# Four attention and MLP blocks over eight sequences of 128 tokens

A Trainium2 kernel in raw Bass, and a series of changes to it. Each change is traced through the code, then its result is given.

Loop `A` runs blocks L0 and L1, the loops named `B1` and `B2` run the wide-head attention of L2 but for its first and last pair of heads, and loop `C` runs the MLP of L2 and then L3; in `A` and `C` a turn handles two streams of two batches each. `say` attaches a semaphore increment to an instruction and records event names, and `wait` makes an engine wait for the latest `say` of each event it names. `block` projects stream 0 unless `started` is true, then calls `attention`, where `staged` issues `scores`, `softmax`, `turn`, `weigh`, `divide`, `features` and `project` of successive units at fixed lags and first runs any callback that `at` holds for the step. Projections of stream 1 rotate through the PSUM banks 4 to 7 (`UPPER`) and fill a bank under its event `bank k drained`; `scores` owns banks 0 to 3, `turn` banks 4 and 5, `weigh` bank 6, `features` and `project` bank 7. With `n_src` 1 there are 8 units and stream 1 starts at unit 4; with `n_src` 2 there are 16 and it starts at unit 8.

## The inputs

The reference program's inputs, by name, type and shape:

~~~text
x: float32 [8, 128, 256]
ctx_2048: float32 [8, 128, 256]
mask_BxS2_bf1: bool [8, 128]
mask_BxS2_ik0: int32 [8, 128]
mask_1x1xSxS2_fc1: float32 [1, 1, 128, 128]
mask_Bx1xSxS2_ff1: float32 [8, 1, 128, 128]
L0_xattn_ln1_w: float32 [256]
L0_xattn_ln1_b: float32 [256]
L0_xattn_q_w: float32 [256, 256]
L0_xattn_q_b: float32 [256]
L0_xattn_k_w: float32 [256, 256]
L0_xattn_k_b: float32 [256]
L0_xattn_v_w: float32 [256, 256]
L0_xattn_v_b: float32 [256]
L0_xattn_cproj_w: float32 [256, 256]
L0_xattn_cproj_b: float32 [256]
L0_xattn_ln2_w: float32 [256]
L0_xattn_ln2_b: float32 [256]
L0_xattn_fc_w: float32 [256, 1024]
L0_xattn_fc_b: float32 [1024]
L0_xattn_proj_w: float32 [1024, 256]
L0_xattn_proj_b: float32 [256]
L1_xattn_q_w: float32 [256, 256]
L1_xattn_q_b: float32 [256]
L1_xattn_kv_w: float32 [256, 512]
L1_xattn_kv_b: float32 [512]
L1_xattn_out_w: float32 [256, 256]
L1_xattn_out_b: float32 [256]
L1_xattn_postnorm_w: float32 [256]
L1_xattn_mlp_w1: float32 [256, 1024]
L1_xattn_mlp_b1: float32 [1024]
L1_xattn_mlp_w2: float32 [1024, 256]
L1_xattn_mlp_b2: float32 [256]
L2_xattn_ln1_scale: float32 [256]
L2_xattn_ln1_offset: float32 [256]
L2_xattn_wq1: float32 [256, 2048]
L2_xattn_bq1: float32 [2048]
L2_xattn_wk1: float32 [256, 2048]
L2_xattn_bk1: float32 [2048]
L2_xattn_wv1: float32 [256, 2048]
L2_xattn_bv1: float32 [2048]
L2_xattn_wo1: float32 [2048, 256]
L2_xattn_bo1: float32 [256]
L2_xattn_bias_k1: float32 [1, 1, 16, 128]
L2_xattn_bias_v1: float32 [1, 1, 16, 128]
L2_xattn_ln2_scale: float32 [256]
L2_xattn_ln2_offset: float32 [256]
L2_xattn_wq2: float32 [256, 2048]
L2_xattn_bq2: float32 [2048]
L2_xattn_wk2: float32 [256, 2048]
L2_xattn_bk2: float32 [2048]
L2_xattn_wv2: float32 [256, 2048]
L2_xattn_bv2: float32 [2048]
L2_xattn_wo2: float32 [2048, 256]
L2_xattn_bo2: float32 [256]
L2_xattn_bias_k2: float32 [1, 1, 16, 128]
L2_xattn_bias_v2: float32 [1, 1, 16, 128]
L2_xattn_ln_mlp_scale: float32 [256]
L2_xattn_ln_mlp_offset: float32 [256]
L2_xattn_w_fc1: float32 [256, 1024]
L2_xattn_b_fc1: float32 [1024]
L2_xattn_w_fc2: float32 [1024, 256]
L2_xattn_b_fc2: float32 [256]
L3_xattn_ln1_s: float32 [256]
L3_xattn_ln1_b: float32 [256]
L3_xattn_w_qkv: float32 [256, 768]
L3_xattn_b_qkv: float32 [768]
L3_xattn_w_ao: float32 [256, 256]
L3_xattn_b_ao: float32 [256]
L3_xattn_ln2_s: float32 [256]
L3_xattn_ln2_b: float32 [256]
L3_xattn_w_q: float32 [256, 256]
L3_xattn_b_q: float32 [256]
L3_xattn_w_kv: float32 [256, 512]
L3_xattn_b_kv: float32 [512]
L3_xattn_w_co: float32 [256, 256]
L3_xattn_b_co: float32 [256]
L3_xattn_ln3_s: float32 [256]
L3_xattn_ln3_b: float32 [256]
L3_xattn_w1: float32 [256, 1024]
L3_xattn_b1: float32 [1024]
L3_xattn_w2: float32 [1024, 256]
L3_xattn_b2: float32 [256]
~~~

## The kernel

This version passes the check below. Parts that the changes do not touch are left out, as marked.

~~~python
import numpy as np
import concourse.bass as bass
from concourse import mybir
from concourse.alu_op_type import AluOpType as ALU
from contextlib import ExitStack, contextmanager
F32 = mybir.dt.float32
F32R = mybir.dt.float32r
ACT = mybir.ActivationFunctionType
AX = mybir.AxisListType
P = 128
B, S, D = 8, 128, 256
H, HD = 16, 16
HK = 128
F = 1024
G = 4
NG = B // G
NS = 2
SB = G // NS
T = SB * S
C = D // P
FC = F // P
HC = P // HD
BANK = 512
BIG = 3.4028234663852886e38
COLS = [("L0_ln1_w", 2), ("L0_ln1_b", 2), ("L0_q_b", 2), ("L0_k_b", 2), ("L0_v_b", 2), ("L0_ln2_w", 2),
# ... lines 26 to 32 left out
NCOL = sum(n for _, n in COLS)
ROWS = ["L0_cproj_b", "L0_proj_b", "L1_out_b", "L1_mlp_b2", "L2_bo1", "L2_bo2", "L2_b_fc2", "L3_b_ao", "L3_b_co",
        "L3_b2"]
WEIGHTS_A = [("L0_q_w", D, D), ("L0_k_w", D, D), ("L0_v_w", D, D), ("L0_cproj_w", D, D), ("L0_fc_w", D, F), ("L0_proj_w", F, D),
             ("L1_q_w", D, D), ("L1_k_w", D, D), ("L1_v_w", D, D), ("L1_out_w", D, D), ("L1_mlp_w1", D, F), ("L1_mlp_w2", F, D)]
WEIGHTS_C = [("L2_w_fc1", D, F), ("L2_w_fc2", F, D), ("L3_w_qkv", D, 3 * D), ("L3_w_ao", D, D), ("L3_w_q", D, D),
             ("L3_w_kv", D, 2 * D), ("L3_w_co", D, D), ("L3_w1", D, F), ("L3_w2", F, D)]
WEIGHT_COLS = sum(k // P * n for _, k, n in WEIGHTS_A)
assert WEIGHT_COLS == sum(k // P * n for _, k, n in WEIGHTS_C)
class Counter:
    def __init__(self, sem, base):
        self.sem, self.base, self.here = sem, base, 0
class Program:
# ... lines 46 to 54 left out
    def counter(self, name):
        if name not in self.counters:
            sem = self.ctx.enter_context(self.nc.semaphore(f"s_{name}"))
            seed = self.plan.get("seed", {}).get(name, 0)
            if seed:
                self.nc.sync.sem_inc(sem, seed)
            self.counters[name] = Counter(sem, seed)
        return self.counters[name]
    def say(self, name, instr, *events):
        c = self.counter(name)
        by = 1 if name in self.engines else 16
        instr.then_inc(c.sem, by)
        c.here += by
        for event in events:
            self.said[event] = (name, c.here, 0)
            self.found["events"].add(event)
        return instr
    def wait(self, engine, *events):
        most = {}
        for event in events:
            if event not in self.said:
                assert self.turn is None or event not in self.plan.get("events", ()), event
                continue
            name, value, back = self.said[event]
            value -= back * self.step.get(name, 0)
            most[name] = max(most.get(name, value), value)
        for name, value in most.items():
            if self.reached.get((engine, name), value - 1) >= value:
                continue
            self.reached[engine, name] = value
            c = self.counters[name]
            at = c.base + value
            if self.turn is not None and self.step.get(name, 0):
                at = self.turn * self.step[name] + at
            self.engines[engine].wait_ge(c.sem, at)
            if engine == "SP":
                self.wait_ahead(engine)
    def wait_ahead(self, engine):
        if self.turn is None:
            return
        if engine not in self.idle:
            self.idle[engine] = self.ctx.enter_context(self.nc.semaphore(f"idle_{engine}"))
        self.engines[engine].sem_inc(self.idle[engine], 1)
# ... lines 98 to 111 left out
    def loop(self, name, turns, but=()):
# ... lines 113 to 122 left out
        self.found[name] = {"step": step, "said": {e: (n, v) for e, (n, v, b) in self.said.items() if not b and n not in but}}
        for n, v in step.items():
            self.found["seed"][n] = max(self.found["seed"].get(n, 0), v)
            self.counters[n].base += (turns - 1) * v
        self.turn, self.step, self.reached = None, {}, {}
        self.said = {e: (n, v, 0) for e, (n, v, b) in self.said.items() if not b}
def staged(n, stages, at=None):
    for t in range(n + max(lag for lag, _ in stages)):
        if at and t in at:
            at[t]()
        for lag, stage in stages:
            if 0 <= t - lag < n:
                stage(t - lag)
def build(nc, ins, out, plan):
    with ExitStack() as ctx:
# ... lines 138 to 140 left out
        def sb(name, shape, where=ctx, dtype=F32):
            return where.enter_context(nc.sbuf_tensor(name, shape, dtype))
        psum = ctx.enter_context(nc.psum_tensor("psum", [P, 8, BANK], F32))
        def bank(k):
            return psum[:, k, :]
# ... lines 146 to 148 left out
        col_rows = sb("col_rows", [P, 2, P])
        rows = sb("rows", [P, len(ROWS), D])
        half = sb("half", [P, SB])
        weights = sb("weights", [P, WEIGHT_COLS])
        x_all = sb("x_all", [P, B, D])
        ctxT_all = sb("ctxT_all", [P, C, B * S])
        hT_all = sb("hT_all", [P, C, B * S])
        col, at = {}, 0
        for name, n in COLS:
            col[name] = cols[:, at:at + n]
            at += n
        def row(name):
            return rows[:, ROWS.index(name), :]
# ... lines 162 to 165 left out
        def place_weights(table):
            at = 0
            for name, k, n in table:
                w[name] = weights[:, at:at + k // P * n].rearrange("p (c n) -> p c n", n=n)
                at += k // P * n
        pool.memset(half[:, :], -0.5)
        say("POOL", pool.memset(ident[:, :], 0.0), "ident cleared")
# ... lines 173 to 186 left out
            say("PE", pe.transpose(bank(1)[:, k * P:k * P + n], col_rows[0:n, k, :], ident[0:n, 0:n]), "cols turned")
        wait("DVE", "cols turned")
        say("DVE", dve.tensor_copy(cols[:, :], bank(1)[:, 0:NCOL]), "cols made", "bank 1 drained")
        wait("DVE", "cols made")
        scale16 = float(1.0 / np.sqrt(np.float32(HD)))
        scaleK = float(1.0 / np.sqrt(np.float32(HK)))
        scale_of = {"L0_q_b": scale16, "L1_q_b": 1.0 / HD, "L3_b_q": scale16, "L2_bq1": scaleK, "L2_bq2": scaleK}
        for name, scale in scale_of.items():
            dve.tensor_scalar(col[name], col[name], scale, None, ALU.mult)
        dve.tensor_scalar(col["L3_b_qkv"][:, 0:C], col["L3_b_qkv"][:, 0:C], scale16, None, ALU.mult)
        for j in "12":
            say("DVE", dve.tensor_tensor(col["L2_bk" + j], col["L2_bk" + j], col["L2_bias_k" + j], ALU.subtract), "cols made")
        lin = {"bank": 0, "engine": 0}
        def next_bank(of):
            lin["bank"] += 1
            return of[lin["bank"] % len(of)]
        def next_engine():
            lin["engine"] += 1
            return ("ACT", "DVE")[lin["engine"] % 2]
        ALL = tuple(range(8))
        UPPER = (4, 5, 6, 7)
        LOWER = (0, 1, 2, 3)
        def affine(e, dst, src, scale, bias, *events):
            if e == "ACT":
                i = act.activation(dst, src, ACT.Identity, bias=0.0 if bias is None else bias,
                                   scale=1.0 if scale is None else scale)
            elif bias is None:
                i = dve.tensor_scalar(dst, src, 1.0 if scale is None else scale, None, ALU.mult)
            elif scale is None:
                i = dve.tensor_scalar(dst, src, bias, None, ALU.add)
            else:
                i = dve.tensor_scalar(dst, src, scale, bias, ALU.mult, ALU.add)
            say(e, i, *events)
        def norm(tag, x, batches, xn, st, rms=False):
            eps = 1e-6 if rms else 1e-5
            lo, hi = batches[0], batches[-1] + 1
            mean = st["mv"][:, lo:hi, 0]
            var = st["mv"][:, lo:hi, 1]
            wait("DVE", tag + "x ready")
            for b in batches:
                say("DVE", dve.bn_stats(st["bn"][:, 6 * b:6 * b + 6], x[:, b, :]), tag + "stats")
            wait("DVE", tag + "stats", tag + "ve read")
            p.wait_ahead("DVE")
            for b in batches:
                say("DVE", dve.bn_aggr(st["mv"][:, b, :], st["bn"][:, 6 * b:6 * b + 6]), tag + "moments")
            wait("DVE", tag + "moments")
            if rms:
                say("DVE", dve.tensor_tensor(st["ve"][:, lo:hi], mean, mean, ALU.mult), tag + "mean squared")
                wait("DVE", tag + "mean squared")
                say("DVE", dve.scalar_tensor_tensor(out=st["ve"][:, lo:hi], in0=st["ve"][:, lo:hi], scalar=eps, in1=var,
                                                    op0=ALU.add, op1=ALU.add), tag + "ve")
            else:
                say("DVE", dve.tensor_scalar(st["ve"][:, lo:hi], var, eps, None, ALU.add), tag + "ve")
            wait("POOL", tag + "ve")
            say("POOL", pool.tensor_tensor(st["rstd"][:, lo:hi], st["ve"][:, lo:hi], half[:, 0:hi - lo], ALU.pow),
                tag + "rstd", tag + "ve read")
            wait("DVE", tag + "rstd", tag + "xn turned")
            for b in batches:
                if rms:
                    i = dve.tensor_scalar(xn[:, b, :], x[:, b, :], st["rstd"][:, b:b + 1], None, ALU.mult)
                else:
                    i = dve.tensor_scalar(xn[:, b, :], x[:, b, :], st["mv"][:, b, 0:1], st["rstd"][:, b:b + 1],
                                          ALU.subtract, ALU.mult)
                say("DVE", i, tag + "xn ready", tag + "x normed")
        def to_features(src, ready, turned, dst, dst_ready, dst_free, scale=None, bias=None, banks=ALL, engine=None):
            k = next_bank(banks)
            wait("PE", ready, f"bank {k} drained")
            for c in range(C):
                for b in range(SB):
                    i = pe.transpose(bank(k)[:, (c * SB + b) * P:(c * SB + b + 1) * P], src[:, b, c * P:(c + 1) * P], ident[:, :])
            say("PE", i, f"bank {k} filled", turned)
            e = engine or next_engine()
            wait(e, f"bank {k} filled", *dst_free)
            for c in range(C):
                affine(e, dst[:, c, :], bank(k)[:, c * T:(c + 1) * T], None if scale is None else scale[:, c:c + 1],
                       None if bias is None else bias[:, c:c + 1], dst_ready, f"bank {k} drained")
        def linear_features(wt, src, ready, used, outs, drain, banks=ALL):
            for m in outs[::2]:
                k = next_bank(banks)
# ... lines 266 to 271 left out
                drain(m, k)
        def linear_tokens(wt, src, ready, used, banks=ALL):
            k = next_bank(banks)
            wait("PE", ready, f"bank {k} drained")
# ... lines 276 to 281 left out
        class Stream:
            def __init__(self, t, where, n_src):
                def b(name, shape):
                    return sb(t + name, shape, where)
# ... lines 286 to 297 left out
            def fetch(self, turn, k):
                t = self.t
                wait("ACT", t + "x stored", t + "x copied", t + "x normed", t + "x turned", t + "cT used")
                p.wait_ahead("ACT")
                say("ACT", act.copy(self.x[:, :, :], x_all[:, bass.ds(turn * G + k * SB, SB), :]), t + "x ready")
                say("ACT", act.copy(self.cT[:, :, :], ctxT_all[:, :, bass.ds(turn * G * S + k * T, T)]), t + "cT ready")
            def norm(self, x=None, batches=range(SB), rms=False):
                norm(self.t, self.x if x is None else x, list(batches), self.xn, self.st, rms)
            def normed_features(self, scale, bias, banks=ALL):
                t = self.t
                to_features(self.xn, t + "xn ready", t + "xn turned", self.hT, t + "hT ready", [t + "hT used"], scale, bias, banks)
            def residual(self, name):
                t = self.t
                wait("POOL", t + "x ready", t + "xb used", t + "x normed")
                say("POOL", pool.tensor_tensor(self.xb[:, :, :], self.x[:, :, :],
                                               row(name).unsqueeze(1).to_broadcast([P, SB, D]), ALU.add), t + "xb ready", t + "x copied")
            def queries(self, wt, bias, scale, banks=ALL):
                t = self.t
                def drain(m, k):
                    wait("DVE", f"bank {k} filled", t + "qT spread 0", t + "qT spread 1")
                    for n in range(2):
                        affine("DVE", self.qT[:, n, :], bank(k)[:, n * T:(n + 1) * T], scale, bias[:, n:n + 1],
                               t + "qT ready", f"bank {k} drained")
                    self.spread()
                linear_features(wt, self.hT, t + "hT ready", t + "hT used", range(C), drain, banks)
            def spread(self):
# ... lines 324 to 328 left out
                say("POOL", pool.tensor_tensor(self.qm[:, 1, :, :], self.qT[:, 1:2, :].to_broadcast([P, HC, T]),
                                               of_head[:, :].unsqueeze(2).to_broadcast([P, HC, T]), ALU.mult),
                    t + "qm 1 ready", t + "qT spread 1")
            def keys(self, wt, bias, src, ready, used, s, banks=ALL):
                t = self.t
                def drain(m, k):
                    wait("ACT", f"bank {k} filled", t + "kT used")
                    for n in range(2):
                        affine("ACT", self.kT[:, n, s, :], bank(k)[:, n * T:(n + 1) * T], None, bias[:, n:n + 1], t + f"kT {s} ready",
                               f"bank {k} drained")
                linear_features(wt, src, ready, used, range(C), drain, banks)
            def values(self, wt, src, ready, used, s, banks=ALL):
                t = self.t
                k = linear_tokens(wt, src, ready, used, banks)
                wait("ACT", f"bank {k} filled", t + "vaug used")
                affine("ACT", self.vaug[:, s, :, :, 0:HD].rearrange("p b h d -> p (b h) d"),
                       bank(k).rearrange("p (g d) -> p g d", d=HD), None, None, t + "vaug ready", f"bank {k} drained")
            def mlp_up(self, w1, b1, func, outs=range(FC), banks=ALL):
                t = self.t
                def drain(m, k):
                    wait("ACT", f"bank {k} filled", t + "aT used", t + "qm used")
                    for n in range(2):
                        say("ACT", act.activation(self.aT[:, m + n, :], bank(k)[:, n * T:(n + 1) * T], func,
                                                  bias=b1[:, m + n:m + n + 1]), t + "aT ready", f"bank {k} drained")
                linear_features(w1, self.hT, t + "hT ready", t + "hT used", outs, drain, banks)
# ... lines 354 to 365 left out
        def attention(streams, sh, n_src, mask_stage, v_bias, w_out, into_xb, after, at):
            per = 8 // n_src
            nk = n_src * S
            n_batch = H // per
            units = [(s, b, k * per // HC, k * per % HC, k % 2) for s in streams for b in range(SB) for k in range(n_batch)]
            def drained(r):
                return f"bank {2 * r} drained", f"bank {2 * r + 1} drained"
            def scores(u):
                s, b, c, h0, r = units[u]
                wait("PE", s.t + f"qm {c} ready", *(s.t + f"kT {n} ready" for n in range(n_src)), *drained(r))
                both = psum[:, 2 * r:2 * r + 2, :].rearrange("p g k -> p (g k)")
                for n in range(per):
                    i = pe.matmul(both[:, n * nk:(n + 1) * nk], s.qm[:, c, h0 + n, b * S:(b + 1) * S],
                                  s.kT[:, c, 0:n_src, b * S:(b + 1) * S], start=True, stop=True)
                say("PE", i, f"banks {r} scored", s.t + "qm used", s.t + "kT used")
            def softmax(u):
                s, b, _, _, r = units[u]
                v = u % len(sh["tiles"])
                tile = sh["tiles"][v]
                tv = tile[:, :].rearrange("p (h k) -> p h k", k=nk)
# ... lines 386 to 396 left out
            def turn(u):
                v = u % len(sh["tiles"])
                for n in range(2):
                    wait("PE", f"tile {v} exp", f"bank {4 + n} drained")
# ... lines 401 to 404 left out
                    say("ACT", act.copy(sh["PT"][:, u % 2, n, :], bank(4 + n)), f"PT {u % 2} {n} ready", f"bank {4 + n} drained")
            def weigh(u):
                s, b, c, h0, _ = units[u]
                if u % n_batch == 0:
                    wait("PE", "bank 6 drained")
# ... lines 410 to 416 left out
                say("PE", i, "bank 6 filled", f"PT {u % 2} used", s.t + "vaug used")
            def last(stage):
                return lambda u: stage(*units[u][0:2]) if u % n_batch == n_batch - 1 else None
            def divide(s, b):
                t = s.t
                ov = bank(6)[:, 0:H * 17].rearrange("p (h d) -> p h d", d=17)
                wait("DVE", "bank 6 filled", t + "on turned")
                say("DVE", dve.reciprocal(s.rec[:, :].unsqueeze(2), ov[:, :, 16:17]), t + "rec")
                wait("DVE", t + "rec")
                say("DVE", dve.tensor_tensor(s.on[:, :].rearrange("p (h d) -> p h d", d=HD), ov[:, :, 0:HD],
                                             s.rec[:, :].unsqueeze(2).to_broadcast([P, H, HD]), ALU.mult), t + "on ready", "bank 6 drained")
            def features(s, b):
                t = s.t
                wait("PE", t + "on ready", "bank 7 drained")
                for c in range(C):
                    i = pe.transpose(bank(7)[:, c * P:(c + 1) * P], s.on[:, c * P:(c + 1) * P], ident[:, :])
                say("PE", i, "bank 7 filled", t + "on turned")
                wait("DVE", "bank 7 filled", t + f"OT {b} used")
                for c in range(C):
                    affine("DVE", s.OT[:, b, c, :], bank(7)[:, c * P:(c + 1) * P], None, v_bias[:, c:c + 1], t + f"OT {b} ready", "bank 7 drained")
            def project(s, b):
                t = s.t
                wait("PE", t + f"OT {b} ready", "bank 7 drained")
                for c in range(C):
                    i = pe.matmul(bank(7)[:, 0:D], s.OT[:, b, c, :], w_out[:, c, :], start=c == 0, stop=c == C - 1)
                say("PE", i, "bank 7 filled", t + f"OT {b} used")
                wait("DVE", "bank 7 filled", t + "xb ready", *([] if into_xb else [t + "x copied", t + "x turned"]))
                say("DVE", dve.tensor_tensor((s.xb if into_xb else s.x)[:, b, :], bank(7)[:, 0:D], s.xb[:, b, :], ALU.add),
                    t + "x ready", t + "xb used", "bank 7 drained")
                after(s, b)
            staged(len(units), [(2, turn), (0, scores), (0, softmax), (3, weigh), (3, last(divide)), (4, last(features)),
                                (5, last(project))], at)
        def shared_buffers(where, t):
            return {"tiles": [sb(f"{t}tile{k}", [P, 2 * BANK], where) for k in range(3)],
                    "PT": sb(t + "PT", [P, 2, 2, BANK], where), "max": sb(t + "max", [P, 2, 8], where)}
        def block(streams, sh, project_in, n_src, mask_stage, v_bias, w_out, row_out, into_xb, rms, meanwhile, started=False):
            for s in streams[1:] if started else streams:
                s.residual(row_out)
            if not started:
                project_in(streams[0], ALL)
            n_units = NS * SB * 2 * n_src
            at = {2: lambda: project_in(streams[1], UPPER)}
            at.update({n_units + (2 if n_src == 1 else 0) + k: f for k, f in enumerate(meanwhile)})
            attention(streams, sh, n_src, mask_stage, v_bias, w_out, into_xb,
                      lambda s, b: s.norm(s.xb if into_xb else s.x, [b], rms), at)
        class MLP:
            def __init__(self, streams, scale_bias, w1, b1, func, w2, row_out, after=lambda s: None, loaded=()):
                self.streams, self.scale_bias, self.up, self.w2 = streams, scale_bias, (w1, b1, func), w2
                self.row_out, self.after, self.loaded = row_out, after, loaded
            def begin(self, banks=LOWER):
                wait("PE", *self.loaded)
                first = self.streams[0]
                first.residual(self.row_out)
                first.normed_features(*self.scale_bias, banks)
            def meanwhile(self):
                first = self.streams[0]
                return [self.begin] + [lambda outs=outs: first.mlp_up(*self.up, outs, LOWER) for outs in (range(FC // 2), range(FC // 2, FC))]
            def rest(self):
                first, second = self.streams
                second.residual(self.row_out)
                second.normed_features(*self.scale_bias)
                first.mlp_down(self.w2)
                self.after(first)
                second.mlp_up(*self.up)
                second.mlp_down(self.w2)
                self.after(second)
            def all(self):
                self.begin(ALL)
                self.streams[0].mlp_up(*self.up)
                self.rest()
        raw = {f"{n}{k}": sb(f"raw {n}{k}", [P, C, HK]) for n in "qk" for k in range(2)}
        raw["v"], raw["o"] = sb("raw v", [P, C, 2 * HK]), sb("raw o", [P, 2, D])
        def load_qk_weights(j, k, head):
            for n in "qk":
                wait("SP", f"w{n}{k} cut")
                say(f"dma_w{n}{k}", sp.dma_start(raw[f"{n}{k}"][:, :, :], ins[f"w{n}{j}"].rearrange("(c p) n -> p c n", p=P)[:, :, bass.ds(head * HK, HK)]),
                    f"w{n}{k} loaded")
        def load_first(j):
            load_qk_weights(j, 1, 0)
        with ExitStack() as scope:
            streams = [Stream(f"A{k} ", scope, 2) for k in range(NS)]
            sh = shared_buffers(scope, "A ")
            m0 = sb("m0", [P, B, S], scope)
# ... lines 500 to 506 left out
            late, done = ("L0 attention weights", "L0 MLP weights", "L1 weights"), 0
            for counter, n in zip(late, (4, 6, len(WEIGHTS_A))):
                until = sum(k // P * cols_ for _, k, cols_ in WEIGHTS_A[:n])
                say(counter, sp.dma_start(weights[:, done:until], ins["weights_a"][:, done:until]), counter)
# ... lines 511 to 517 left out
                to_features(ctx_raw[:, n * SB:(n + 1) * SB, :], "ctx loaded", "ctx turned", ctxT_all[:, :, n * T:(n + 1) * T], "ctxT ready", [])
            say("POOL", pool.memset(m1[:, :, 1, :], 0.0), "m1 cleared")
            wait("DVE", "key masks loaded")
            dve.tensor_scalar(m0[:, :, :].rearrange("p b s -> p (b s)"), m0_raw, 0.0, -BIG, ALU.is_equal, ALU.mult)
            say("DVE", dve.tensor_scalar(m1[:, :, 0, :], m1_raw.rearrange("p (b s) -> p b s", b=B), 0.0, -BIG, ALU.is_equal,
                                         ALU.mult), "masks made")
            load_first(1)
            with p.loop("A", NG, but=late + ("dma_wq1", "dma_wk1")) as turn:
                for k, s in enumerate(streams):
                    s.fetch(turn, k)
                    s.norm()
                def key_mask(mask, n):
                    def stage(s, b, sc, tv, per, nk, v, drained):
                        i = turn * G + streams.index(s) * SB + b
                        mb = mask[:, bass.ds(i, 1), :].to_broadcast([P, per, nk])
                        say("DVE", dve.tensor_tensor(tv, sc, mb, ALU.add), f"tile {v} masked", *drained)
                    return stage
                def project_in0(s, banks):
                    t = s.t
                    wait("PE", "L0 attention weights")
                    s.normed_features(col["L0_ln1_w"], col["L0_ln1_b"], banks)
                    s.queries(w["L0_q_w"], col["L0_q_b"], scale16, banks)
                    s.keys(w["L0_k_w"], col["L0_k_b"], s.cT, t + "cT ready", t + "cT used", 0, banks)
                    s.values(w["L0_v_w"], s.cT, t + "cT ready", t + "cT used", 0, banks)
                mlp = MLP(streams, (col["L0_ln2_w"], col["L0_ln2_b"]), w["L0_fc_w"], col["L0_fc_b"], ACT.Gelu_apprx_tanh,
                          w["L0_proj_w"], "L0_proj_b", loaded=("L0 MLP weights",))
                block(streams, sh, project_in0, 1, key_mask(m0, 1), col["L0_v_b"], w["L0_cproj_w"], "L0_cproj_b", False, False,
                      mlp.meanwhile())
                mlp.rest()
                def project_in1(s, banks):
                    t = s.t
                    wait("PE", "L1 weights")
                    to_features(s.x, t + "x ready", t + "x turned", s.hT, t + "hT ready", [t + "hT used"], banks=banks)
                    s.queries(w["L1_q_w"], col["L1_q_b"], 1.0 / HD, banks)
                    for n, (src, name) in enumerate(((s.cT, "cT"), (s.hT, "hT"))):
                        s.keys(w["L1_k_w"], col["L1_k_b"], src, f"{t}{name} ready", f"{t}{name} used", n, banks)
                        s.values(w["L1_v_w"], src, f"{t}{name} ready", f"{t}{name} used", n, banks)
                mlp = MLP(streams, (col["L1_postnorm_w"], None), w["L1_mlp_w1"], col["L1_mlp_b1"], ACT.Gelu_apprx_tanh,
                          w["L1_mlp_w2"], "L1_mlp_b2", lambda s: s.norm())
                block(streams, sh, project_in1, 2, key_mask(m1[:, :, :, :].rearrange("p b n s -> p b (n s)"), 2), col["L1_v_b"],
                      w["L1_out_w"], "L1_out_b", True, True, mlp.meanwhile())
                mlp.rest()
                for k, s in enumerate(streams):
                    t = s.t
                    to_features(s.xn, t + "xn ready", t + "xn turned", hT_all[:, :, bass.ds(turn * G * S + k * T, T)], t + "hT_all", [],
                                col["L2_ln1_scale"], col["L2_ln1_offset"], engine="DVE")
                    wait("POOL", t + "x ready")
                    p.wait_ahead("POOL")
                    say("POOL", pool.tensor_tensor(x_all[:, bass.ds(turn * G + k * SB, SB), :], s.x[:, :, :],
                                                   row("L2_bo1").unsqueeze(1).to_broadcast([P, SB, D]), ALU.add), t + "x stored")
        p.everyone()
        place_weights(WEIGHTS_C)
        with ExitStack() as scope:
            NP_ = H // 2
            PIECE = WEIGHT_COLS // (NP_ - 2)
            def b2(name, shape):
                return sb(f"B {name}", shape, scope)
            def parts(name, shape):
                return [sb(f"B {name} {part}", shape, scope, F32R) for part in ("hi", "lo")]
            PASSES = ((0, 0), (0, 1), (1, 0))
            cut = {n: parts(n, [P, 2, t.shape[-1]]) for n, t in raw.items()}
            hT, cT = parts("hT", [P, C, B * S]), parts("cT", [P, C, B * S])
            qT = [b2(f"qT{k}", [P, B * S]) for k in range(2)]
# ... lines 581 to 583 left out
            PT = b2("PT", [P, 2, 2, BANK])
            OT = [parts(f"OT{k}", [P, B * S]) for k in range(2)]
# ... lines 586 to 592 left out
            def cut_all(src, dst, name):
                for c in range(C):
                    say("ACT", act.copy(dst[0][:, c, :], src[:, c, :]), f"{name} hi")
                    wait("DVE", f"{name} hi")
                    say("DVE", dve.tensor_tensor(dst[1][:, c, :], src[:, c, :], dst[0][:, c, :], ALU.subtract), f"{name} cut")
            def cut_weights(n):
                wait("POOL", f"w{n} loaded", f"{n} projected")
                p.wait_ahead("POOL")
                say("POOL", pool.tensor_copy(cut[n][0][:, :, :], raw[n][:, :, :]), f"w{n} hi")
                wait("POOL", f"w{n} hi")
                say("POOL", pool.tensor_tensor(cut[n][1][:, :, :], raw[n][:, :, :], cut[n][0][:, :, :], ALU.subtract), f"w{n} cut")
            def cross_attention(j):
                def load_qk_biases(k, head):
                    wait("POOL", f"q {k} ready", f"k {k} ready")
                    p.wait_ahead("POOL")
                    pool.tensor_copy(bcol[:, k, 0:1], col[f"L2_bq{j}"][:, bass.ds(head, 1)])
                    say("POOL", pool.tensor_copy(bcol[:, k, 1:2], col[f"L2_bk{j}"][:, bass.ds(head, 1)]), f"bias {k} ready")
                def load_v(turn):
                    wait("SP", "wv cut")
                    say("dma_wv", sp.dma_start(raw["v"][:, :, :], ins[f"wv{j}"].rearrange("(c p) n -> p c n", p=P)[:, :, bass.ds(turn * 2 * HK, 2 * HK)]),
                        "wv loaded")
                def load_o(turn):
                    wait("SP", "wo cut")
                    say("dma_wo", sp.dma_start(raw["o"][:, :, :], ins[f"wo{j}"].rearrange("(h p) n -> p h n", p=P)[:, bass.ds(turn * 2, 2), :]),
                        "wo loaded")
                def load_bias_v(turn):
                    wait("POOL", "OT 0 ready", "OT 1 ready")
                    p.wait_ahead("POOL")
                    say("POOL", pool.tensor_copy(bvcol[:, :], col[f"L2_bias_v{j}"][:, bass.ds(turn * 2, 2)]), "bias_v ready")
# ... lines 622 to 635 left out
                def values(n, turn, b_):
                    wait("PE", "wv cut", f"bank {b_} drained")
                    for k in range(2):
                        for c in range(C):
                            for cp, wp in PASSES:
                                i = pe.matmul(bank(b_)[:, k * 2 * HK:(k + 1) * 2 * HK], cT[cp][:, c, (2 * n + k) * S:(2 * n + k + 1) * S],
                                              cut["v"][wp][:, c, :], start=(c, cp, wp) == (0, 0, 0), stop=c == C - 1 and cp == 1)
                    say("PE", i, f"bank {b_} filled", "v projected")
                    wait("DVE", f"bank {b_} filled", "v 1 weighed")
                    say("DVE", dve.tensor_tensor(vv[:, 2 * n:2 * n + 2, :], bank(b_).rearrange("p (k d) -> p k d", k=2),
                                                 bv[:, bass.ds(turn * 2 * HK, 2 * HK)].unsqueeze(1).to_broadcast([P, 2, 2 * HK]), ALU.add),
                        f"bank {b_} drained", "v ready")
                def scores(h):
                    wait("PE", f"q {1 - h} ready", f"k {1 - h} ready", f"bank {2 * h} drained", f"bank {2 * h + 1} drained")
                    for b in range(B):
                        i = pe.matmul(bank(2 * h + b // 4)[:, (b % 4) * S:(b % 4 + 1) * S], qT[h][:, b * S:(b + 1) * S],
                                      kT[h][:, b * S:(b + 1) * S], start=True, stop=True)
                    say("PE", i, f"bank {2 * h} filled", f"head {h} scored")
# ... lines 654 to 678 left out
                def turn_weights(h):
                    for n in range(2):
# ... lines 681 to 685 left out
                        say("ACT", act.copy(PT[:, h, n, :], bank(4 + n)), f"PT {h} {n} ready", f"bank {4 + n} drained")
                def weigh(h):
                    for n in range(2):
                        wait("PE", f"PT {h} {n} ready", "v ready", f"bank {6 + n} drained")
# ... lines 690 to 699 left out
                def output(n, b_):
# ... lines 701 to 708 left out
                    say("DVE", dve.tensor_tensor(x_all[:, 2 * n:2 * n + 2, :], x_all[:, 2 * n:2 * n + 2, :],
                                                 bank(b_).rearrange("p (k d) -> p k d", k=2), ALU.add), f"x {n} added", f"bank {b_} drained")
                def pair(turn, first, last):
                    load_qk_weights(j, 0, turn * 2 + 1)
                    load_qk_biases(0, turn * 2 + 1)
# ... lines 714 to 738 left out
                    for n in ("o",) if last else ("q1", "k1", "o"):
                        cut_weights(n)
                    scores(1)
                    exponentials(1)
                    for n in range(4):
                        values(n, turn, 4 + n)
                    divide_by_sum(1)
                    turn_weights(0)
                    if not last:
                        project("q", 1, 0, (0, 1))
                    weigh(0)
                    turn_weights(1)
                    if not last:
                        project("k", 1, 0, (2, 3))
                    weigh(1)
                say("dma_bv", sp.dma_start(bv[:, :], ins[f"bv{j}"].partition_broadcast(P)), "bv loaded")
                say("dma_bv", sp.dma_start(PT[:, :, :, :].rearrange("p a b c -> p (a b c)"), ins[f"bias_v{j}"].partition_broadcast(P)), "bv loaded")
# ... lines 756 to 764 left out
                project("k", 1, 0, (2, 3))
                pair(0, True, False)
                with p.loop(f"B{j}", NP_ - 2) as turn:
                    if j == 1:
                        say("weights C", sp.dma_start(weights[:, bass.ds(turn * PIECE, PIECE)], ins["weights_c"][:, bass.ds(turn * PIECE, PIECE)]))
                    pair(turn + 1, False, False)
                pair(NP_ - 1, False, True)
                for n in range(4):
                    output(n, n)
# ... lines 774 to 776 left out
            for n in range(B // SB):
                x_, t = xs[n % 2], f"N{n % 2} "
                wait("ACT", t + "x normed")
                say("ACT", act.copy(x_[:, :, :], x_all[:, n * SB:(n + 1) * SB, :]), t + "x ready")
                norm(t, x_, list(range(SB)), xn[n % 2], norm_st[n % 2])
                wait("POOL", t + "x ready")
                pool.tensor_tensor(x_all[:, n * SB:(n + 1) * SB, :], x_all[:, n * SB:(n + 1) * SB, :],
# ... lines 784 to 789 left out
        with ExitStack() as scope:
            streams = [Stream(f"C{k} ", scope, 1) for k in range(NS)]
            sh = shared_buffers(scope, "C ")
            ms = sb("ms", [P, 2, 1, S], scope)
# ... lines 794 to 800 left out
            with p.loop("C", NG) as turn:
                for k, s in enumerate(streams):
                    s.fetch(turn, k)
                    s.norm()
                wait("POOL", "group mask used")
                p.wait_ahead("POOL")
                say("POOL", pool.tensor_copy(mg[:, :, :, :], mc[:, :, bass.ds(turn * G, G), :]), "group mask")
                MLP(streams, (col["L2_ln_mlp_scale"], col["L2_ln_mlp_offset"]), w["L2_w_fc1"], col["L2_b_fc1"], ACT.Gelu,
                    w["L2_w_fc2"], "L2_b_fc2", lambda s: s.norm()).all()
                def float_mask(mask, which):
                    def stage(s, b, sc, tv, per, nk, v, drained):
                        i = which(streams.index(s) * SB + b)
                        wait("DVE", "group mask")
                        say("DVE", dve.tensor_tensor(tv, sc, mask[:, 0, i:i + 1, :].to_broadcast([P, per, S]), ALU.mult),
                            f"tile {v} multiplied", *drained)
                        wait("DVE", f"tile {v} multiplied")
                        say("DVE", dve.tensor_tensor(tv, tv, mask[:, 1, i:i + 1, :].to_broadcast([P, per, S]), ALU.add),
                            f"tile {v} masked", "group mask used")
                    return stage
                def project_self(s, banks):
                    wt, bq, t = w["L3_w_qkv"], col["L3_b_qkv"], s.t
                    s.normed_features(col["L3_ln1_s"], col["L3_ln1_b"], banks)
                    s.queries(wt[:, :, 0:D], bq[:, 0:2], scale16, banks)
                    s.keys(wt[:, :, D:2 * D], bq[:, 2:4], s.hT, t + "hT ready", t + "hT used", 0, banks)
                    s.values(wt[:, :, 2 * D:3 * D], s.hT, t + "hT ready", t + "hT used", 0, banks)
                def project_cross(s, banks):
                    wt, bk, t = w["L3_w_kv"], col["L3_b_kv"], s.t
                    s.normed_features(col["L3_ln2_s"], col["L3_ln2_b"], banks)
                    s.queries(w["L3_w_q"], col["L3_b_q"], scale16, banks)
                    s.keys(wt[:, :, 0:D], bk[:, 0:2], s.cT, t + "cT ready", t + "cT used", 0, banks)
                    s.values(wt[:, :, D:2 * D], s.cT, t + "cT ready", t + "cT used", 0, banks)
                first = streams[0]
                mlp = MLP(streams, (col["L3_ln3_s"], col["L3_ln3_b"]), w["L3_w1"], col["L3_b1"], ACT.Gelu_apprx_tanh,
                          w["L3_w2"], "L3_b2")
                block(streams, sh, project_self, 1, float_mask(ms, lambda i: 0), col["L3_b_qkv"][:, 4:6], w["L3_w_ao"],
                      "L3_b_ao", False, False, [lambda: first.residual("L3_b_co"), lambda: project_cross(first, LOWER)])
                block(streams, sh, project_cross, 1, float_mask(mg, lambda i: i), col["L3_b_kv"][:, 2:4], w["L3_w_co"],
                      "L3_b_co", False, False, mlp.meanwhile(), started=True)
                mlp.rest()
                for k, s in enumerate(streams):
                    wait("SP", s.t + "x ready")
                    say(f"dma_out{k}", sp.dma_start(out.rearrange("b s d -> s b d")[:, bass.ds(turn * G + k * SB, SB), :], s.x[:, :, :]), s.t + "x stored")
        p.everyone()
        return p.found
INPUTS = {
    "x": (B, S, D), "ctx": (B, S, D), "mask_bf1": (B * S,), "mask_ik0": (B * S,), "mask_fc1": (S, S),
    "mask_ff1": (B, S, S), "cols": (NCOL, P), "rows": (len(ROWS) * D,),
    "bv1": (H * HK,), "bv2": (H * HK,), "bias_v1": (H * HK,), "bias_v2": (H * HK,),
    "wq1": (D, H * HK), "wk1": (D, H * HK), "wv1": (D, H * HK), "wo1": (H * HK, D),
    "wq2": (D, H * HK), "wk2": (D, H * HK), "wv2": (D, H * HK), "wo2": (H * HK, D),
    "weights_a": (P, WEIGHT_COLS), "weights_c": (P, WEIGHT_COLS),
}
INPUT_TYPES = {"mask_bf1": mybir.dt.uint8, "mask_ik0": mybir.dt.int32}
def declare_and_build(nc, plan):
    ins = {n: nc.dram_tensor(f"in_{n}", s, INPUT_TYPES.get(n, F32), kind="ExternalInput").ap() for n, s in INPUTS.items()}
    out = nc.dram_tensor("out_0", (B, S, D), F32, kind="ExternalOutput").ap()
    return build(nc, ins, out, plan)
def kernel(**inputs):
    import concourse.bacc as bacc
    from concourse.bass_utils import run_bass_kernel_spmd as run
    plan = declare_and_build(bacc.Bacc("TRN2", target_bir_lowering=False, num_devices=1), {})
    nc = bacc.Bacc("TRN2", target_bir_lowering=False, num_devices=1)
    declare_and_build(nc, plan)
    full = {k.replace("_xattn", ""): np.asarray(v) for k, v in inputs.items()}
    kvw, kvb = full["L1_kv_w"].reshape(D, D, 2), full["L1_kv_b"].reshape(D, 2)
    full["L1_k_w"], full["L1_v_w"], full["L1_k_b"], full["L1_v_b"] = kvw[..., 0], kvw[..., 1], kvb[:, 0], kvb[:, 1]
# ... lines 867 to 875 left out
    for n in INPUTS:
        if n not in arrays:
            src = full[n] if n in full else full["L2_" + n]
            arrays[n] = src.reshape(INPUTS[n])
    arrays = {f"in_{n}": np.ascontiguousarray(a) for n, a in arrays.items()}
    r = run(nc, [arrays], core_ids=[0])
    return r.results[0]["out_0"]
~~~

## The check

Each version is built for the chip and then run in the instruction-level simulator with its race detector on. The run must end, and the outputs must be finite and agree with the reference within bounds. A version can fail by a data race (a PSUM bank conflict among them), a semaphore race, a deadlock, NaN or inf, wrong values, a read of memory that it has not written, or a refusal by the build. The simulator fills memory that was never written with NaN and refuses most reads of bytes that still belong to an earlier tile.

## Change 1, to the kernel above

~~~diff
--- before.py
+++ after.py
@@ -205,6 +205,7 @@
             return ("ACT", "DVE")[lin["engine"] % 2]
         ALL = tuple(range(8))
         UPPER = (4, 5, 6, 7)
+        FEED = {1: 1, 2: 2}
         LOWER = (0, 1, 2, 3)
         def affine(e, dst, src, scale, bias, *events):
             if e == "ACT":
@@ -453,9 +454,10 @@
             for s in streams[1:] if started else streams:
                 s.residual(row_out)
             if not started:
-                project_in(streams[0], ALL)
+                list(project_in(streams[0], ALL))
             n_units = NS * SB * 2 * n_src
-            at = {2: lambda: project_in(streams[1], UPPER)}
+            second = project_in(streams[1], UPPER)
+            at = {k: lambda n=n: [next(second, None) for _ in range(n)] for k, n in FEED.items()}
             at.update({n_units + (2 if n_src == 1 else 0) + k: f for k, f in enumerate(meanwhile)})
             attention(streams, sh, n_src, mask_stage, v_bias, w_out, into_xb,
                       lambda s, b: s.norm(s.xb if into_xb else s.x, [b], rms), at)
@@ -536,7 +538,9 @@
                     t = s.t
                     wait("PE", "L0 attention weights")
                     s.normed_features(col["L0_ln1_w"], col["L0_ln1_b"], banks)
+                    yield
                     s.queries(w["L0_q_w"], col["L0_q_b"], scale16, banks)
+                    yield
                     s.keys(w["L0_k_w"], col["L0_k_b"], s.cT, t + "cT ready", t + "cT used", 0, banks)
                     s.values(w["L0_v_w"], s.cT, t + "cT ready", t + "cT used", 0, banks)
                 mlp = MLP(streams, (col["L0_ln2_w"], col["L0_ln2_b"]), w["L0_fc_w"], col["L0_fc_b"], ACT.Gelu_apprx_tanh,
@@ -548,7 +552,9 @@
                     t = s.t
                     wait("PE", "L1 weights")
                     to_features(s.x, t + "x ready", t + "x turned", s.hT, t + "hT ready", [t + "hT used"], banks=banks)
+                    yield
                     s.queries(w["L1_q_w"], col["L1_q_b"], 1.0 / HD, banks)
+                    yield
                     for n, (src, name) in enumerate(((s.cT, "cT"), (s.hT, "hT"))):
                         s.keys(w["L1_k_w"], col["L1_k_b"], src, f"{t}{name} ready", f"{t}{name} used", n, banks)
                         s.values(w["L1_v_w"], src, f"{t}{name} ready", f"{t}{name} used", n, banks)
@@ -820,20 +826,24 @@
                 def project_self(s, banks):
                     wt, bq, t = w["L3_w_qkv"], col["L3_b_qkv"], s.t
                     s.normed_features(col["L3_ln1_s"], col["L3_ln1_b"], banks)
+                    yield
                     s.queries(wt[:, :, 0:D], bq[:, 0:2], scale16, banks)
+                    yield
                     s.keys(wt[:, :, D:2 * D], bq[:, 2:4], s.hT, t + "hT ready", t + "hT used", 0, banks)
                     s.values(wt[:, :, 2 * D:3 * D], s.hT, t + "hT ready", t + "hT used", 0, banks)
                 def project_cross(s, banks):
                     wt, bk, t = w["L3_w_kv"], col["L3_b_kv"], s.t
                     s.normed_features(col["L3_ln2_s"], col["L3_ln2_b"], banks)
+                    yield
                     s.queries(w["L3_w_q"], col["L3_b_q"], scale16, banks)
+                    yield
                     s.keys(wt[:, :, 0:D], bk[:, 0:2], s.cT, t + "cT ready", t + "cT used", 0, banks)
                     s.values(wt[:, :, D:2 * D], s.cT, t + "cT ready", t + "cT used", 0, banks)
                 first = streams[0]
                 mlp = MLP(streams, (col["L3_ln3_s"], col["L3_ln3_b"]), w["L3_w1"], col["L3_b1"], ACT.Gelu_apprx_tanh,
                           w["L3_w2"], "L3_b2")
                 block(streams, sh, project_self, 1, float_mask(ms, lambda i: 0), col["L3_b_qkv"][:, 4:6], w["L3_w_ao"],
-                      "L3_b_ao", False, False, [lambda: first.residual("L3_b_co"), lambda: project_cross(first, LOWER)])
+                      "L3_b_ao", False, False, [lambda: first.residual("L3_b_co"), lambda: list(project_cross(first, LOWER))])
                 block(streams, sh, project_cross, 1, float_mask(mg, lambda i: i), col["L3_b_kv"][:, 2:4], w["L3_w_co"],
                       "L3_b_co", False, False, mlp.meanwhile(), started=True)
                 mlp.rest()
~~~

The four `project_in` functions become generators of three pieces, which `block` exhausts at once for stream 0 unless `started` is true and draws on at steps 1 and 2 through `FEED` for stream 1. Two things are to be checked: whether every caller runs its generator to the end before `scores` reads that stream's `qm` and `kT`, and whether each piece's UPPER bank is drained before `turn` or `weigh` writes it.

Calling a generator function runs none of its body. Stream 0 is driven by `list(project_in(streams[0], ALL))` before `attention` begins, and the cross block's stream 0 by `lambda: list(project_cross(first, LOWER))` at step 8 + 2 + 1 = 11 of the self-attention block. Two `yield` lines make three pieces. `FEED` asks for one `next` at step 1 and two at step 2, with `n` bound by `lambda n=n`, so the third call runs the keys and values to the end. `staged` runs `at[t]()` before the stages, and stream 1's first `scores` is at step 4 or 8. Every `qm` and `kT` is issued before it is read.

`turn` has lag 2 and starts in step 2, after both pieces of that step; it waits for `f"bank {4 + n} drained"` before each of banks 4 and 5. `weigh` starts in step 3, and unit 0 satisfies `u % n_batch == 0`, so PE waits for `"bank 6 drained"`. `said` keeps the latest `say`, which is the projection's drain wherever a piece took that bank. Both places hold.

Verdict: it passes the check.

Result: the version passed the check.

## Change 2, on top of change 1

~~~diff
--- before.py
+++ after.py
@@ -205,7 +205,7 @@
             return ("ACT", "DVE")[lin["engine"] % 2]
         ALL = tuple(range(8))
         UPPER = (4, 5, 6, 7)
-        FEED = {1: 1, 2: 2}
+        FEED = {0: 1, 2: 1, 3: 1}
         LOWER = (0, 1, 2, 3)
         def affine(e, dst, src, scale, bias, *events):
             if e == "ACT":
@@ -445,7 +445,7 @@
                 say("DVE", dve.tensor_tensor((s.xb if into_xb else s.x)[:, b, :], bank(7)[:, 0:D], s.xb[:, b, :], ALU.add),
                     t + "x ready", t + "xb used", "bank 7 drained")
                 after(s, b)
-            staged(len(units), [(2, turn), (0, scores), (0, softmax), (3, weigh), (3, last(divide)), (4, last(features)),
+            staged(len(units), [(0, scores), (2, turn), (0, softmax), (3, weigh), (3, last(divide)), (4, last(features)),
                                 (5, last(project))], at)
         def shared_buffers(where, t):
             return {"tiles": [sb(f"{t}tile{k}", [P, 2 * BANK], where) for k in range(3)],
~~~

Stream 1's three projection pieces move to steps 0, 2 and 3, and `staged` now issues `scores` before `turn` within a step. Two things are to be checked: whether the piece at step 3 is done with bank 6 before `weigh` starts its sums there, and whether `scores`, issued ahead of `turn`, still finds banks 0 to 3 drained and its `qm` and `kT` written.

`at[3]()` issues the keys and values, and `weigh` has lag 3, so unit 0 comes later in that same step 3. No sum of this block stands in bank 6 when the piece is issued. Unit 0 satisfies `u % n_batch == 0`, so PE waits for `"bank 6 drained"`, whose latest `say` is the instruction that drained the projection's last fill of that bank. No key of `FEED` lies beyond 3, so no fill falls between unit 0 and the units that follow. Banks 4 and 5, used by `turn` of unit 0 in step 2, carry the `drained` event of its ACT copies. The piece is done with bank 6 in time.

`scores` writes banks 2r and 2r + 1 with r = `k % 2`. `n_batch` is 2 or 4, so unit u reuses the pair of unit u - 2, and `*drained(r)` waits for the mask instruction issued two steps earlier. `turn` writes banks 4 and 5 and reads a tile, so exchanging the two moves no shared buffer. Stream 1's third `next` is at step 3, ahead of its first `scores` at 4 or 8, which waits for `qm` and `kT`.

Verdict: it passes the check.

Result: the version passed the check.

## Change 3, on top of change 1

~~~diff
--- before.py
+++ after.py
@@ -205,7 +205,7 @@
             return ("ACT", "DVE")[lin["engine"] % 2]
         ALL = tuple(range(8))
         UPPER = (4, 5, 6, 7)
-        FEED = {1: 1, 2: 2}
+        FEED = {0: 1, 1: 1, 3: 1}
         LOWER = (0, 1, 2, 3)
         def affine(e, dst, src, scale, bias, *events):
             if e == "ACT":
~~~

The three pieces of stream 1's projection are now issued one each at steps 0, 1 and 3. Two things are to be checked: whether `kT` and `vaug` of stream 1 are complete before its first `scores` and `weigh`, and whether the keys and values at step 3 take their UPPER banks while bank 6 holds no unfinished sum of `weigh`.

Three `next` calls at steps 0, 1 and 3 exhaust a generator with two `yield` lines. Stream 1's first `scores` is unit 4 at step 4, or unit 8 at step 8, and PE waits there for `qm {c} ready` and each `kT {n} ready`. In `values` one ACT instruction says both `vaug ready` and `f"bank {k} drained"`. PE waits for that drain on banks 4 and 5 in `turn` at step 3, on bank 6 in `weigh` at step 3, and on bank 7 in `features` at step 5, or step 7 with `n_src` 2. `weigh` reaches stream 1 at step 7 or 11, so `vaug` is complete whichever bank it passed through.

`at[3]()` runs before step 3's stages, and `weigh` with lag 3 issues its first unit in that step. The last sum of the preceding attention was emptied by its `divide`, which says `"bank 6 drained"`. Unit 0 has `u % n_batch == 0`, so `weigh` waits for the newest drain before it writes. No piece is left for step 4, so bank 6 holds no unfinished sum when the keys and values take it.

Verdict: it passes the check.

Result: the version passed the check.

## Change 4, on top of change 1

~~~diff
--- before.py
+++ after.py
@@ -205,7 +205,7 @@
             return ("ACT", "DVE")[lin["engine"] % 2]
         ALL = tuple(range(8))
         UPPER = (4, 5, 6, 7)
-        FEED = {1: 1, 2: 2}
+        FEED = {0: 1, 1: 1, 2: 1}
         LOWER = (0, 1, 2, 3)
         def affine(e, dst, src, scale, bias, *events):
             if e == "ACT":
@@ -457,7 +457,7 @@
                 list(project_in(streams[0], ALL))
             n_units = NS * SB * 2 * n_src
             second = project_in(streams[1], UPPER)
-            at = {k: lambda n=n: [next(second, None) for _ in range(n)] for k, n in FEED.items()}
+            at = {k: lambda: next(second, None) for k in FEED}
             at.update({n_units + (2 if n_src == 1 else 0) + k: f for k, f in enumerate(meanwhile)})
             attention(streams, sh, n_src, mask_stage, v_bias, w_out, into_xb,
                       lambda s, b: s.norm(s.xb if into_xb else s.x, [b], rms), at)
~~~

`FEED` now names steps 0, 1 and 2 with one piece each, and the lambda in `at` makes a single `next` call without reading the counts. Two things are to be checked: whether each lambda advances the `second` of its own `block` call, and whether three `next` calls carry every generator through its keys and values before stream 1's `scores`.

`for k in FEED` walks the keys 0, 1 and 2 of the dict, and each lambda names only `second`. That name is a local of `block`, so each call of `block` has its own `second`; the lambdas look it up in that call's frame, and `attention` runs them before the call returns. The program calls `block` four times, with four generators, and each set of lambdas advances its own.

Each `project_in` function has two `yield` lines, hence three pieces. The first `next` issues the features, the second the queries, and the third runs from the second `yield` to the end, where the default `None` absorbs the stop. In `project_in1` the loop over `cT` and `hT` contains no `yield`, so both slots of `kT` and `vaug` belong to the third call. That call is at step 2, and stream 1's first `scores` is at step 4 or 8. `turn` of unit 0 follows the callback in step 2 and waits for `f"bank {4 + n} drained"`; `weigh` of unit 0 waits for `"bank 6 drained"` in step 3. Every generator finishes in time.

Verdict: it passes the check.

Result: the version passed the check.

## Change 5, on top of change 1

~~~diff
--- before.py
+++ after.py
@@ -205,7 +205,7 @@
             return ("ACT", "DVE")[lin["engine"] % 2]
         ALL = tuple(range(8))
         UPPER = (4, 5, 6, 7)
-        FEED = {1: 1, 2: 2}
+        FEED = {1: 2, 2: 1}
         LOWER = (0, 1, 2, 3)
         def affine(e, dst, src, scale, bias, *events):
             if e == "ACT":
~~~

`FEED` now issues two pieces of stream 1's projection, the features and the queries, at step 1 and the keys and values at step 2. Two things are to be checked: whether each lambda's `n` makes three `next` calls in all, reaching the end of the generator, and whether the pieces at step 2 leave banks 4 and 5 drained before `turn` writes them.

`lambda n=n: [next(second, None) for _ in range(n)]` fixes `n` as a default when the dict is built, so the callback of step 1 holds 2 and that of step 2 holds 1. Two calls run the features and the queries, stopping at the second `yield`; the third runs the keys and values and meets the end of the body. That is three calls for three pieces in every `project_in`, and the last precedes stream 1's first `scores` at step 4, or step 8 with `n_src` 2.

In step 2 `staged` first runs `at[2]()` and then the stages, of which `turn` with lag 2 takes unit 0. The third piece makes two fills with `n_src` 1 and four with `n_src` 2, so in L1 it uses every member of `UPPER` once. `keys` and `values` empty them on ACT and say `f"bank {k} drained"`. `turn` waits on PE for `f"bank {4 + n} drained"` before it writes either bank, and `said` holds the newest drain. Bank 6 is guarded in the same way one step later by `weigh` of unit 0, and bank 7 later by `features`. Banks 4 and 5 are empty when `turn` writes them.

Verdict: it passes the check.

Result: the version passed the check.

## Change 6, to the kernel above

~~~diff
--- before.py
+++ after.py
@@ -548,7 +548,9 @@
                     t = s.t
                     wait("PE", "L1 weights")
                     to_features(s.x, t + "x ready", t + "x turned", s.hT, t + "hT ready", [t + "hT used"], banks=banks)
+                    yield
                     s.queries(w["L1_q_w"], col["L1_q_b"], 1.0 / HD, banks)
+                    yield
                     for n, (src, name) in enumerate(((s.cT, "cT"), (s.hT, "hT"))):
                         s.keys(w["L1_k_w"], col["L1_k_b"], src, f"{t}{name} ready", f"{t}{name} used", n, banks)
                         s.values(w["L1_v_w"], src, f"{t}{name} ready", f"{t}{name} used", n, banks)
~~~

Two `yield` statements are added to `project_in1`, making it a generator function, and the code that calls it is left as printed. Two things are to be checked: whether `block` executes the whole body of `project_in1` for each stream, and whether the second slot of `kT` and `vaug`, with the `L1` queries in `qm`, is written before `attention` reads it.

`block` contains `project_in(streams[0], ALL)` as a bare statement and `lambda: project_in(streams[1], UPPER)` at step 2. With `yield` in its body, `project_in1` returns a generator object from each call, and no printed line of `block` iterates it. Neither stream executes a single statement of that body, from `wait("PE", "L1 weights")` to the last `values`.

The streams are built as `Stream(f"A{k} ", scope, 2)`, so `kT` has two source slots. `project_in0` passes slot 0 to `keys` and `values`; only the loop over `enumerate(((s.cT, "cT"), (s.hT, "hT")))` in `project_in1` passes slot 1. `scores` of the L1 block reads `s.kT[:, c, 0:n_src, b * S:(b + 1) * S]` with `n_src` 2, both slots. Its waits are no help, for an event that was never said is passed over by `continue`. Slot 0 holds L0 keys, and `qm` no L1 queries, which would spoil the values; `vaug` is read only at step 3. Before any of that, unit 0 of stream 0 reads slot 1 of `kT` in step 0 of the first turn, and nothing has written it.

Verdict: it reads memory that it has not written, or goes out of bounds.

Result: the version read memory that it had not written, or went out of bounds.

~~~text
RuntimeError: Attempt to read data for sbuf tensor A0 kT (id: 28) accessed memory that's partially uninitialized
~~~

## Change 7, on top of change 4

~~~diff
--- before.py
+++ after.py
@@ -205,7 +205,7 @@
             return ("ACT", "DVE")[lin["engine"] % 2]
         ALL = tuple(range(8))
         UPPER = (4, 5, 6, 7)
-        FEED = {0: 1, 1: 1, 2: 1}
+        FEED = (2, 3, 4)
         LOWER = (0, 1, 2, 3)
         def affine(e, dst, src, scale, bias, *events):
             if e == "ACT":
~~~

`FEED` becomes the tuple `(2, 3, 4)`, so stream 1's features, queries, and keys with values are issued one piece at each of those steps. Two things are to be checked: whether the piece at step 4 takes no UPPER bank that holds an undrained sum of `weigh`, and whether stream 1's `qm` and `kT` are issued before its first `scores`.

`at[4]()` issues `keys` and `values` before step 4's stages. `weigh` has lag 3: unit 0 puts its sums in bank 6 in step 3, unit 1 in step 4, and `divide` follows unit 1. `wait("PE", "bank 6 drained")` stands under `if u % n_batch == 0`, so with `n_batch` 2 unit 1 does not wait. In the self-attention block the rotation gives stream 1's four fills banks 7, 4, 5 and 6, so `values` fills bank 6 between the two units. `turn` in step 4 waits for bank 5, which covers the ACT drains of `keys` and not the next ACT instruction, the read of bank 6 into `vaug`. Unit 1's matmuls write bank 6 with nothing ordering them after that read. The Trainium skill, page "PSUM — Partial Sum Buffer", makes this a collision.

The fill also destroys unit 0's sums, as L1's four fills do on bank 6; that shows only when outputs are compared, after the race has stopped the run.

Stream 1's queries come at step 3 and its keys at step 4, ahead of `scores` of unit 4, so that place holds.

Verdict: it fails with a data race.

Result: the version failed with a data race.

~~~text
PsumBankConflict: PSUM bank conflict (core 0): PE WRITE(psum) and the earlier Activation READ(psum) both use PSUM bank 6, partitions 0-31, and nothing orders them: the earlier instruction is Activation instruction #548 and engine PE is only synchronized with Activation instructions through #547. Two engines may not access one 2048-byte PSUM bank within the same 32-partition quadrant at the same time, reads included and whether or not their bytes overlap (here partitions 0-127 on Activation and 0-127 on PE): the bank is one single-ported RAM per partition and the hardware does not arbitrate. On trn2 the NEFF runs to completion and NRT reports TRAINIUM_NC_ERROR_TYPE_PSUM_COLLISION (NRT_EXEC_COMPLETED_WITH_ERR, code 1004), a colliding read can return corrupted data and a colliding Activation or DVE write is mostly dropped; measured for every pairing of a PE write, an Activation read or write and a DVE read or write in one block, clean across quadrants and across banks. Order the two with a semaphore wait, or put them on different banks. (neuron-cc's scheduler fences such pairs, in a pass concourse does not run; Tile serializes the accesses to each PSUM bank.)
[cut]
~~~

## Change 8, on top of change 5

~~~diff
--- before.py
+++ after.py
@@ -843,7 +843,7 @@
                 mlp = MLP(streams, (col["L3_ln3_s"], col["L3_ln3_b"]), w["L3_w1"], col["L3_b1"], ACT.Gelu_apprx_tanh,
                           w["L3_w2"], "L3_b2")
                 block(streams, sh, project_self, 1, float_mask(ms, lambda i: 0), col["L3_b_qkv"][:, 4:6], w["L3_w_ao"],
-                      "L3_b_ao", False, False, [lambda: first.residual("L3_b_co"), lambda: list(project_cross(first, LOWER))])
+                      "L3_b_ao", False, False, [lambda: first.residual("L3_b_co"), lambda: project_cross(first, LOWER)])
                 block(streams, sh, project_cross, 1, float_mask(mg, lambda i: i), col["L3_b_kv"][:, 2:4], w["L3_w_co"],
                       "L3_b_co", False, False, mlp.meanwhile(), started=True)
                 mlp.rest()
~~~

The `list` call around `project_cross(first, LOWER)` is removed from the lambda in the self-attention block's `meanwhile` list. Two things are to be checked: whether that lambda still runs the body of `project_cross` for stream 0, and whether stream 0's `qm`, `kT` and `vaug` hold the cross-attention projections when the block with `started=True` begins its `scores`.

`project_cross` has two `yield` lines. The lambda at step 8 + 2 + 1 = 11 of the self-attention block now returns `project_cross(first, LOWER)`, a generator object, to `staged`, where `at[t]()` drops the value. Nothing calls `next` on it, so no transpose, query, key or value of the cross-attention is issued for stream 0.

The next `block` has `started=True`, so the line under `if not started:` is skipped, and `second` serves stream 1 only. Stream 0's `qm`, `kT` and `vaug` were last written by `list(project_in(streams[0], ALL))` in the self-attention block, with `L3_w_qkv` and `hT`. `scores` of units 0 to 3 waits for `qm {c} ready` and `kT 0 ready`, events that those instructions already said, so it goes on at once and `weigh` uses the old `vaug`. The bytes are written and ordered, so no read is refused and nothing races. Stream 0 repeats self-attention operands under the cross mask, and `cT` never enters. It carries batches 0, 1, 4 and 5 of the eight, and half of the output is computed from wrong operands.

Verdict: it gives wrong values.

Result: the version gave wrong values.

~~~text
output 0 (8, 128, 256): relative error 9.141e-02 (under 2e-2 is asked for); farthest at (4, 34, 55): 0.7358570098876953 for 1.397548794746399
~~~
